# Perceiver block: cross-attention, linear attention and routed expert feed-forward

A Trainium2 kernel in raw Bass, and a series of changes to it. Each change is traced through the code, then its result is given.

The kernel runs five hand-synchronised engine streams over 512 latent rows of width 512, held in `xs` as four tiles of 128 rows. Cross-attention over 8192 keys comes first, in 64 steps, then a linear attention, then a router with four gated experts and a causal convolution. The operands of `project` are split into a high and a low `float32r` part, and it sums three products of them in PSUM. For each normalised or intermediate tile that goes into `xT`, the tensor engine transposes into a bank, `high_xT` copies the high part on the scalar engine and `low_xT` subtracts it on the vector engine. The eight PSUM banks are reused from stage to stage, and order rests on semaphores such as `xnT_psum`, `xh_ready` and `xl_ready`, which count on through all five passes over the tiles.

## The inputs

The reference program's inputs, by name, type and shape:

~~~text
x: float32 [1, 512, 512]
ctx_1024: float32 [1, 8192, 512]
L0_xattn_Wq: float32 [512, 512]
L0_xattn_bq: float32 [512]
L0_xattn_Wk: float32 [512, 512]
L0_xattn_bk: float32 [512]
L0_xattn_Wv: float32 [512, 512]
L0_xattn_bv: float32 [512]
L0_xattn_Wo: float32 [512, 512]
L0_xattn_bo: float32 [512]
L0_attn_W_qkv: float32 [512, 1536]
L0_attn_qn_w: float32 [512]
L0_attn_kn_w: float32 [512]
L0_attn_W_out: float32 [512, 512]
L0_attn_b_out: float32 [512]
L0_ffn_Wr: float32 [512, 8]
L0_ffn_router_bias: float32 [8]
L0_ffn_Wg: float32 [4, 512, 256]
L0_ffn_Wu: float32 [4, 512, 256]
L0_ffn_Wd: float32 [4, 256, 512]
L0_ffn_conv_w: float32 [4, 1, 512]
L0_ffn_conv_b: float32 [512]
~~~

## The kernel

This version passes the check below. Parts that the changes do not touch are left out, as marked.

~~~python
from contextlib import ExitStack
import concourse.bass as bass
from concourse import mybir
ALU = mybir.AluOpType
ACT = mybir.ActivationFunctionType
AX = mybir.AxisListType
F32 = mybir.dt.float32
F32R = mybir.dt.float32r
P = 128
D = 512
C = D // P
T = 512
TT = T // P
KEYS = 8192
KB = 512
NB = KEYS // KB
KC = KB // P
STEPS = NB * TT
GROUP = 2 * TT
GROUPS = STEPS // GROUP
HALF = T // 2
SCALE = float(D // 16) ** -0.5
LN_EPS = 1e-5
RMS_EPS = 1e-6
DEN_EPS = 1e-6
TOP_EPS = 1e-9
DH = 32
HG = P // DH
VW = P + HG
E = 8
EM = 4
HID = 256
IC = HID // P
M = EM * IC
TAPS = 4
WARM = 10
PAD = TAPS - 1
LOWEST = -3.0e38
ARENA = 184
PIECE = C * HID
PIECES = [("g", 0), ("u", 0), ("g", 1), ("u", 1), ("d", 0), ("g", 2), ("u", 2), ("d", 1), ("g", 3), ("u", 3),
          ("d", 2), ("d", 3)]
COLS = {}
NCOLS = 0
for _name, _n in (("bq", C), ("bk", C), ("bv", C), ("qn", C), ("conv_b", C), ("conv_w", C * TAPS), ("wr", C * E)):
    COLS[_name] = NCOLS
    NCOLS += _n
ROWS = {"bo": (0, D), "kn": (D, 2 * D), "b_out": (2 * D, 3 * D), "rb": (3 * D, 3 * D + E)}
NROWS = 3 * D + E
def perceiver_block(nc, x, ctx_t, ctx_n, wq_t, wk_in, wv_t, wo_t, wqkv_in, wout_in, pieces, cols_in, rows_in, out):
    with ExitStack() as stack:
        def sb(name, shape, dt=F32, on=stack):
            return on.enter_context(nc.sbuf_tensor(name, shape, dt))
        def sem(name):
            return stack.enter_context(nc.semaphore(name))
        bank = stack.enter_context(nc.psum_tensor("bank", [P, 8, 512], F32))
        ident = sb("ident", [P, P])
        cols = sb("cols", [P, NCOLS])
        rows = sb("rows", [P, NROWS])
        xs = sb("xs", [P, TT, D])
        xn = sb("xn", [P, TT, D])
# ... lines 62 to 70 left out
        def col(name, i):
            a = COLS[name] + i
            return cols[:, a:a + 1]
        def row(name):
            a, b = ROWS[name]
            return rows[:, a:b]
        def at(kib, name, shape, dt=F32):
            size = 4
            for n in shape[1:]:
                size *= n
            assert kib * 1024 + size <= ARENA * 1024
            return nc.alloc_sbuf_tensor_at(name, shape, dt, offset=base + int(kib * 1024))
        def parts(kib, name, shape):
            size = 4
            for n in shape[1:]:
                size *= n
            return at(kib, name + "_h", shape, F32R), at(kib + size / 1024, name + "_l", shape, F32R)
# ... lines 88 to 107 left out
        def stat(n, width=1):
            return small[:, n * TT:(n + width) * TT]
# ... lines 110 to 125 left out
        def late_stat(a, *dims):
            n = 1
            for d in dims:
                n *= d
            v = late[:, a:a + n]
            names = " ".join("abc"[:len(dims)])
            sizes = {"abc"[i]: dims[i] for i in range(len(dims))}
            return v.rearrange(f"p ({names}) -> p {names}", **sizes) if len(dims) > 1 else v
# ... lines 134 to 187 left out
        xh_ready = sem("xh_ready")
        xl_ready = sem("xl_ready")
        xf_ready = sem("xf_ready")
        q_psum = sem("q_psum")
        qTh_ready = sem("qTh_ready")
# ... lines 193 to 214 left out
        den_done = sem("den_done")
        inv_ready = sem("inv_ready")
        v_psum = sem("v_psum")
        vTh_ready = sem("vTh_ready")
        vTl_ready = sem("vTl_ready")
        y_psum = sem("y_psum")
        x1_ready = sem("x1_ready")
        bout_added = sem("bout_added")
        q2_psum = sem("q2_psum")
        k2_psum = sem("k2_psum")
        v2_psum = sem("v2_psum")
        q_ssq = sem("q_ssq")
        k_ssq = sem("k_ssq")
        ms_ready = sem("ms_ready")
        rms_ready = sem("rms_ready")
        rrms_ready = sem("rrms_ready")
        qs_ready = sem("qs_ready")
        kw_ready = sem("kw_ready")
        k_ready = sem("k_ready")
        v_ready = sem("v_ready")
        qsT_psum = sem("qsT_psum")
        qrT_ready = sem("qrT_ready")
        kv_psum = sem("kv_psum")
        kv_ready = sem("kv_ready")
        la_psum = sem("la_psum")
# ... lines 240 to 242 left out
        z_psum = sem("z_psum")
        x2_ready = sem("x2_ready")
        route_psum = sem("route_psum")
        sig_ready = sem("sig_ready")
        route_step = sem("route_step")
        scoreT_psum = sem("scoreT_psum")
        cw_ready = sem("cw_ready")
        xs_added = sem("xs_added")
        relu_ready = sem("relu_ready")
        conv_step = sem("conv_step")
        conv_ready = sem("conv_ready")
        g_psum = sem("g_psum")
        u_psum = sem("u_psum")
        silu_ready = sem("silu_ready")
        hid_full_ready = sem("hid_full_ready")
# ... lines 258 to 262 left out
        def wait(eng, s, n):
            if isinstance(n, int) and n <= 0:
                return
            eng.wait_ge(s, n)
        def over_steps(eng, step):
            for i in range(GROUP):
                step(i, i)
            with eng.Fori(1, GROUPS - 1) as g:
                for u in range(GROUP):
                    step(g * GROUP + u, u)
            for u in range(GROUP):
                step(STEPS - GROUP + u, u, last=True)
        block = stack.enter_context(nc.Block())
        @block.sync
        def _(sp):
            for t in range(0, TT, 2):
                for n in range(t, t + 2):
                    sp.dma_start(xs[:, n, :], x[n]).then_inc(x_loaded[n], 16)
                for e in range(t, t + 2):
                    sp.dma_start(wq_raw[:, e, :], wq_t[e]).then_inc(wq_loaded[e], 16)
            sp.dma_start(cols[:], cols_in).then_inc(cols_loaded, 16)
            sp.dma_start(wk_raw[:], wk_in).then_inc(wk_loaded, 16)
            for b in range(2):
                sp.dma_start(raw_t[b][:], ctx_t[b]).then_inc(raw_loaded[b], 16)
                sp.dma_start(raw_n[b][:], ctx_n[b]).then_inc(raw_loaded[b], 16)
            sp.dma_start(rows[:], rows_in.partition_broadcast(P)).then_inc(rows_loaded, 16)
            sp.wait_ge(q_psum, 2 * C)
            sp.dma_start(wv_raw[:], wv_t).then_inc(wv_loaded, 16)
# ... lines 291 to 310 left out
        def _(pool):
            pool.memset(ident[:], 0.0).then_inc(ident_ready, 1)
            pool.wait_ge(ident_ready, 1)
            pool.affine_select(out=ident[:], in_=ident[:], compare_op=ALU.not_equal, fill=1.0, base=0,
                               pattern=[[-1, P]], channel_multiplier=1).then_inc(ident_ready, 1)
            for e in range(C):
                pool.wait_ge(wq_high, e + 1)
                pool.tensor_tensor(wq[1][:, e, :], wq_raw[:, e, :], wq[0][:, e, :].bitcast(F32), ALU.subtract).then_inc(wq_ready, 1)
            pool.wait_ge(wk_high, 1)
            pool.tensor_tensor(wk[1][:], wk_raw[:], wk[0][:].bitcast(F32), ALU.subtract).then_inc(wk_ready, 1)
            pool.memset(ones[:], 1.0).then_inc(ones_ready, 1)
            pool.wait_ge(cols_loaded, 16)
            a = COLS["wr"]
            pool.tensor_copy(wr[0][:].rearrange("p c e -> p (c e)"), cols[:, a:a + C * E]).then_inc(wr_high, 1)
            pool.wait_ge(wr_high, 1)
            pool.tensor_tensor(wr[1][:].rearrange("p c e -> p (c e)"), cols[:, a:a + C * E],
                               wr[0][:].rearrange("p c e -> p (c e)").bitcast(F32), ALU.subtract).then_inc(wr_ready, 1)
            pool.wait_ge(xnT_psum, TT)
            pool.memset(acc[:], 0.0).then_inc(acc_cleared, 1)
# ... lines 330 to 356 left out
            def split_piece(n):
                pool.wait_ge(piece_loaded[n % 2], 16 * (n // 2 + 1))
                pool.tensor_copy(piece[n][0][:], piece_raw[n % 2][:]).then_inc(piece_high, 1)
                pool.wait_ge(piece_high, n + 1)
                pool.tensor_tensor(piece[n][1][:], piece_raw[n % 2][:], piece[n][0][:].bitcast(F32),
                                   ALU.subtract).then_inc(piece_ready, 1)
# ... lines 363 to 378 left out
        def terms_with(e, t):
            return e * TT + t + 1 + 2 * min(TT, IC * (e + 1))
        XT_BANKS = (0, 1, 2, 3)
        Q_BANKS = ((4, 5, 6, 7), (0, 1, 2, 3))
        ON_BANKS = (6, 7, 0, 1)
        V_BANKS = ((2, 3, 4, 5), (6, 7, 0, 1))
        Y_BANKS = (2, 3, 4, 5)
        X1_BANKS = (6, 7, 0, 1)
        KQV_BANKS = (2, 3, 4, 5, 6, 7)
        QT_BANKS = (0, 1)
        KV_BANKS = (2, 3, 4, 5)
        LA_BANKS = (6, 0, 2, 4)
        HEAD_BANKS = (6, 7, 0, 1)
        X2_BANKS = (4, 5, 6, 7)
        MASKS = 2 + 2 * HG + E - 1
        @block.scalar
        def _(act):
            def std_of(n):
                t = n % TT
                act.wait_ge(var_ready, n + 1)
                act.activation(std[:, t:t + 1], var[:, t:t + 1], ACT.Sqrt).then_inc(std_ready, 1)
            def high_xT(n, banks):
                t = n % TT
                act.wait_ge(xnT_psum, n + 1)
                act.copy(xT[0][:, :, t * P:(t + 1) * P],
                         bank[:, banks[t], :].rearrange("p (c t) -> p c t", c=C)).then_inc(xh_ready, 1)
            def apply_of(n):
                t = n % TT
                act.wait_ge(shift_ready, n + 1)
                act.activation(xn[:, t, :], xs[:, t, :], ACT.Identity, bias=shift[:, t:t + 1],
                               scale=rstd[:, t:t + 1]).then_inc(xn_ready, 1)
            def high_wq(e):
                act.wait_ge(wq_loaded[e], 16)
                act.copy(wq[0][:, e, :], wq_raw[:, e, :]).then_inc(wq_high, 1)
            std_of(0)
            apply_of(0)
            std_of(1)
            high_xT(0, XT_BANKS)
            apply_of(1)
            std_of(2)
            high_wq(0)
            high_xT(1, XT_BANKS)
            apply_of(2)
            high_wq(1)
            high_xT(2, XT_BANKS)
            std_of(3)
            high_wq(2)
            apply_of(3)
            high_wq(3)
            high_xT(3, XT_BANKS)
            act.wait_ge(wk_loaded, 16)
            act.copy(wk[0][:], wk_raw[:]).then_inc(wk_high, 1)
            def high_block(u):
                src, dst = (raw_t[0], ct[0][0]) if u < 2 else (raw_n[0], cn[0][0])
                v = 2 * (u % 2)
                act.copy(dst[:, v:v + 2, :], src[:, v:v + 2, :]).then_inc(ctxh_ready, 1)
            def high_q(n):
                c, h = n % C, n // C * HALF
                act.wait_ge(q_psum, n + 1)
                act.activation(qT[0][:, c, h:h + HALF], bank[:, Q_BANKS[n // C][c], h:h + HALF], ACT.Identity,
                               bias=col("bq", c)).then_inc(qTh_ready, 1)
            act.wait_ge(cols_loaded, 16)
            for n in range(C):
                high_q(n)
            act.wait_ge(raw_loaded[0], 32)
            for n in range(C):
                high_block(n)
                high_q(C + n)
            for n in range(2 * C):
                c, h = n % C, n // C * HALF
                act.wait_ge(qk_psum, n + 1)
                act.copy(qk[0][:, c, h:h + HALF], bank[:, Q_BANKS[n // C][c], h:h + HALF]).then_inc(qkh_ready, 1)
            def step(i, u, last=False):
                if not (isinstance(i, int) and i == 0):
                    b = (u - 1) % 2
# ... lines 454 to 465 left out
            def next_high(i, t, nb):
                if t == 0:
                    act.wait_ge(raw_loaded[nb], (i + TT - nb * TT) * 4 + 32)
                if t < 2:
                    wait(act, s_done, i - t)
                    act.copy(ct[nb][0][:, 2 * t:2 * t + 2, :], raw_t[nb][:, 2 * t:2 * t + 2, :]).then_inc(ctxh_ready, 1)
                else:
                    v = 2 * (t - 2)
                    wait(act, pv_done, i - t)
                    act.copy(cn[nb][0][:, v:v + 2, :], raw_n[nb][:, v:v + 2, :]).then_inc(ctxh_ready, 1)
            over_steps(act, step)
            step(STEPS, 0, last=True)
            act.wait_ge(wvo_ready, 2)
            high_xT(TT + 0, ON_BANKS)
            high_xT(TT + 1, ON_BANKS)
            next_high(STEPS, 0, 1)
# ... lines 482 to 491 left out
            for t in range(TT):
                if t >= 2:
                    high_xT(2 * TT + t - 2, X1_BANKS)
                std_of(TT + t)
                apply_of(TT + t)
            act.wait_ge(ctxl_ready, (NB + 2) * TT)
            def root(t, s):
                act.wait_ge(ms_ready, 2 * t + s + 1)
                act.activation(rms[:, t, s:s + 1], rms[:, t, s:s + 1], ACT.Sqrt).then_inc(rms_ready, 1)
            def square_of(t, s, done):
                act.wait_ge(done, t + 1)
                wait(act, q_ssq, 2 * t + s)
                act.activation(square[:], bank[:, KQV_BANKS[(3 * t + s) % 6], :], ACT.Square,
                               accum_out=ssq[:, t, s:s + 1]).then_inc(q_ssq, 1)
                root(t, s)
            def queries(t):
                act.wait_ge(qsT_psum, t + 1)
                for c in range(C):
                    ins = act.activation(qrT[:, c, t * P:(t + 1) * P], bank[:, QT_BANKS[t % 2], c * P:(c + 1) * P],
                                         ACT.Relu, scale=col("qn", c))
                ins.then_inc(qrT_ready, 1)
            for t in range(TT):
# ... lines 514 to 521 left out
                if t < 2:
                    high_xT(2 * TT + t + 2, X1_BANKS)
                if t >= 1:
                    queries(t - 1)
            queries(TT - 1)
            for t in range(TT - 1):
                high_xT(3 * TT + t, HEAD_BANKS)
            def whole_xT(t):
                act.wait_ge(xl_ready, 4 * TT + t + 1)
                act.copy(xf[:, :, PAD + t * P:PAD + (t + 1) * P],
                         bank[:, X2_BANKS[t], :].rearrange("p (c t) -> p c t", c=C)).then_inc(xf_ready, 1)
            std_of(2 * TT)
            apply_of(2 * TT)
            high_xT(3 * TT + 3, HEAD_BANKS)
            std_of(2 * TT + 1)
            apply_of(2 * TT + 1)
            high_xT(4 * TT, X2_BANKS)
            std_of(2 * TT + 2)
            high_xT(4 * TT + 1, X2_BANKS)
            apply_of(2 * TT + 2)
            high_xT(4 * TT + 2, X2_BANKS)
            std_of(2 * TT + 3)
            apply_of(2 * TT + 3)
            high_xT(4 * TT + 3, X2_BANKS)
            for t in range(TT):
                whole_xT(t)
            def high_hid(m):
                act.wait_ge(hid_full_ready, m + 1)
                wait(act, down_psum, (m - 2) * TT)
                act.copy(hid[m % 3][0][:], hid_full[m % 2][:]).then_inc(hidh_ready, 1)
            for m in range(M):
                act.wait_ge(g_psum, m + 1)
                wait(act, hid_full_ready, m - 1)
                act.activation(act_g[m % 2][:], bank[:, m % 2, :], ACT.Silu).then_inc(silu_ready, 1)
                if m >= 1:
                    high_hid(m - 1)
                if m == 1:
                    act.wait_ge(route_psum, 1)
                    act.activation(score_rows[:], bank[0:E, 4, :], ACT.Sigmoid).then_inc(sig_ready, 1)
                if 2 <= m < 2 + TT:
                    t = m - 2
# ... lines 563 to 567 left out
        def _(dve):
            lnc = [0]
            def ln_chain(ins):
                ins.then_inc(ln_step, 1)
                lnc[0] += 1
                dve.wait_ge(ln_step, lnc[0])
            def ln_stats(n):
                t = n % TT
                ln_chain(dve.bn_stats(stats[:, t, :], xs[:, t, :]))
                ln_chain(dve.bn_aggr(mv[:, t, :], stats[:, t, :]))
                dve.tensor_scalar(var[:, t:t + 1], mv[:, t, 1:2], LN_EPS, None, ALU.add).then_inc(var_ready, 1)
            def ln_scale(n):
                t = n % TT
                dve.wait_ge(std_ready, n + 1)
                ln_chain(dve.reciprocal(rstd[:, t:t + 1], std[:, t:t + 1]))
                dve.tensor_scalar(shift[:, t:t + 1], mv[:, t, 0:1], rstd[:, t:t + 1], -1.0, ALU.mult,
                                  ALU.mult).then_inc(shift_ready, 1)
            def low_xT(n, banks):
                t = n % TT
                dve.wait_ge(xh_ready, n + 1)
                dve.tensor_tensor(xT[1][:, :, t * P:(t + 1) * P],
                                  bank[:, banks[t], :].rearrange("p (c t) -> p c t", c=C),
                                  xT[0][:, :, t * P:(t + 1) * P].bitcast(F32), ALU.subtract).then_inc(xl_ready, 1)
            def first_stats(t):
                dve.wait_ge(x_loaded[t], 16)
                ln_stats(t)
            first_stats(0)
            ln_scale(0)
            first_stats(1)
            ln_scale(1)
            first_stats(2)
            low_xT(0, XT_BANKS)
            ln_scale(2)
            low_xT(1, XT_BANKS)
            first_stats(3)
            low_xT(2, XT_BANKS)
            ln_scale(3)
            low_xT(3, XT_BANKS)
            def split_low(t, b, q):
                dve.wait_ge(ctxh_ready, q + 1)
                raw, split = (raw_t, ct) if t < 2 else (raw_n, cn)
                v = 2 * (t % 2)
                dve.tensor_tensor(split[b][1][:, v:v + 2, :], raw[b][:, v:v + 2, :],
                                  split[b][0][:, v:v + 2, :].bitcast(F32),
                                  ALU.subtract).then_inc(ctxl_ready, 1)
            dve.wait_ge(cols_loaded, 16)
            def low_q(n):
                c, h = n % C, n // C * HALF
                dve.wait_ge(qTh_ready, n + 1)
                dve.tensor_scalar(qb[:, c, h:h + HALF], bank[:, Q_BANKS[n // C][c], h:h + HALF], col("bq", c),
                                  col("bk", c), ALU.add, ALU.mult).then_inc(qb_step, 1)
                dve.scalar_tensor_tensor(out=qT[1][:, c, h:h + HALF], in0=bank[:, Q_BANKS[n // C][c], h:h + HALF],
                                         scalar=col("bq", c), in1=qT[0][:, c, h:h + HALF].bitcast(F32), op0=ALU.add,
                                         op1=ALU.subtract).then_inc(qTl_ready, 1)
            def low_qk(n):
                c, h = n % C, n // C * HALF
                dve.wait_ge(qkh_ready, n + 1)
                dve.tensor_tensor(qk[1][:, c, h:h + HALF], bank[:, Q_BANKS[n // C][c], h:h + HALF],
                                  qk[0][:, c, h:h + HALF].bitcast(F32), ALU.subtract).then_inc(qkl_ready, 1)
            for n in range(C):
                low_q(n)
# ... lines 629 to 702 left out
            for t in range(TT):
# ... lines 704 to 706 left out
                ln_stats(TT + t)
                ln_scale(TT + t)
                if t >= 2:
                    low_xT(2 * TT + t - 2, X1_BANKS)
            def over_rms(t, s):
                n = 2 * t + s
                dve.wait_ge(q_ssq, n + 1)
                dve.tensor_scalar(rms[:, t, s:s + 1], ssq[:, t, s:s + 1], 1.0 / D, RMS_EPS, ALU.mult,
                                  ALU.add).then_inc(ms_ready, 1)
                dve.wait_ge(rms_ready, n + 1)
                dve.reciprocal(rrms[:, t, s:s + 1], rms[:, t, s:s + 1]).then_inc(rrms_ready, 1)
# ... lines 718 to 731 left out
            for t in range(TT):
                dve.wait_ge(la_psum, t + 1)
                la = bank[:, LA_BANKS[t]:LA_BANKS[t] + 2, 0:2 * VW].rearrange("p b (g w) -> p b g w", g=2)
                dve.tensor_scalar(norm[:, t].rearrange("p (b g) h -> p b g h", b=2), la[:, :, :, P:VW], DEN_EPS, None,
                                  ALU.add).then_inc(norm_ready, 1)
                dve.wait_ge(norm_ready, t + 1)
                dve.reciprocal(rnorm[:, t], norm[:, t]).then_inc(rnorm_ready, 1)
                dve.wait_ge(rnorm_ready, t + 1)
                for b in range(2):
                    ins = dve.tensor_tensor(
                        heads[:, t, b * 2 * P:(b + 1) * 2 * P].rearrange("p (g h e) -> p g h e", g=2, h=HG),
                        la[:, b, :, 0:P].rearrange("p g (h e) -> p g h e", h=HG),
                        rnorm[:, t, 2 * b:2 * b + 2, :].unsqueeze(3).to_broadcast([P, 2, HG, DH]), ALU.mult)
                ins.then_inc(heads_ready, 1)
                if 1 <= t < TT - 1:
                    low_xT(3 * TT + t - 1, HEAD_BANKS)
            for t in range(TT):
                dve.wait_ge(z_psum, t + 1)
                dve.wait_ge(bout_added, t + 1)
                dve.tensor_tensor(xs[:, t, :], xs[:, t, :], bank[:, HEAD_BANKS[t], :], ALU.add).then_inc(x2_ready, 1)
                dve.wait_ge(x2_ready, t + 1)
                ln_stats(2 * TT + t)
                if t < 2:
                    low_xT(3 * TT + 2 + t, HEAD_BANKS)
                else:
                    low_xT(4 * TT + 2 * (t - 2), X2_BANKS)
                ln_scale(2 * TT + t)
                if t == 2:
                    low_xT(4 * TT + 1, X2_BANKS)
            low_xT(4 * TT + 3, X2_BANKS)
            rc = [0]
            def route(ins):
                ins.then_inc(route_step, 1)
                rc[0] += 1
                dve.wait_ge(route_step, rc[0])
            def router():
                dve.wait_ge(scoreT_psum, 1)
                scores = bank[:, 5, 0:TT * E].rearrange("p (t e) -> p t e", t=TT)
                dve.tensor_copy(sig[:], scores).then_inc(route_step, 1)
                rc[0] += 1
                route(dve.tensor_tensor(biased[:], scores, row("rb").unsqueeze(1).to_broadcast([P, TT, E]), ALU.add))
                for t in range(TT):
                    mine = biased[:, t, :].unsqueeze(2).to_broadcast([P, E, E])
                    others = biased[:, t, :].unsqueeze(1).to_broadcast([P, E, E])
                    dve.tensor_tensor(above[:, t], others, mine, ALU.is_gt)
                    ins = dve.tensor_tensor(tied[:, t], others, mine, ALU.is_equal)
                route(ins)
                route(dve.tensor_tensor(tied[:], tied[:], lower[:].unsqueeze(1).to_broadcast([P, TT, E, E]), ALU.mult))
                route(dve.tensor_tensor(above[:], above[:], tied[:], ALU.add))
                route(dve.reduce_sum(rank[:], above[:], AX.X))
                route(dve.scalar_tensor_tensor(out=gate[:], in0=rank[:], scalar=1.5, in1=sig[:], op0=ALU.is_lt, op1=ALU.mult))
                route(dve.reduce_sum(gsum[:], gate[:], AX.X))
                route(dve.tensor_scalar(gsum[:], gsum[:], TOP_EPS, None, ALU.add))
                route(dve.reciprocal(grec[:], gsum[:]))
                dve.tensor_tensor(cw[:], gate[:], grec[:].unsqueeze(2).to_broadcast([P, TT, E]), ALU.mult).then_inc(cw_ready, 1)
                dve.wait_ge(cw_ready, 1)
                route(dve.tensor_tensor(cw_id[:], cw[:, :, 4], cw[:, :, 6], ALU.add))
            def experts(m):
                dve.wait_ge(silu_ready, m + 1)
                dve.wait_ge(u_psum, m + 1)
                wait(dve, hid_ready, m - 1)
                dve.tensor_tensor(hid_full[m % 2][:], act_g[m % 2][:], bank[:, 2 + m % 2, :], ALU.mult).then_inc(hid_full_ready, 1)
            def low_hid(m):
                dve.wait_ge(hidh_ready, m + 1)
                dve.tensor_tensor(hid[m % 3][1][:], hid_full[m % 2][:], hid[m % 3][0][:].bitcast(F32),
                                  ALU.subtract).then_inc(hid_ready, 1)
            terms = [0]
            last_term = [0] * TT
            def add_term(t, in0, scalar):
                wait(dve, xs_added, last_term[t])
                if scalar is None:
                    ins = dve.tensor_tensor(xs[:, t, :], xs[:, t, :], in0, ALU.add)
                else:
                    ins = dve.scalar_tensor_tensor(out=xs[:, t, :], in0=in0, scalar=scalar, in1=xs[:, t, :],
                                                   op0=ALU.mult, op1=ALU.add)
                ins.then_inc(xs_added, 1)
                terms[0] += 1
                last_term[t] = terms[0]
            def add_expert(e):
                for t in range(TT):
                    dve.wait_ge(down_psum, (e * IC + IC - 1) * TT + t + 1)
                    add_term(t, bank[:, 4 + t, :], cw[:, t, e:e + 1])
            convc = [0]
            def conv_chain(ins):
                ins.then_inc(conv_step, 1)
                convc[0] += 1
                dve.wait_ge(conv_step, convc[0])
            dve.wait_ge(pads_ready, 2)
            dve.wait_ge(xf_ready, TT)
            for m in range(M):
                if m >= 4 and m % IC == 0:
# ... lines 823 to 833 left out
                if 2 <= m < 2 + C:
                    c = m - 2
                    def tap(j):
                        return cols[:, COLS["conv_w"] + c * TAPS + j:COLS["conv_w"] + c * TAPS + j + 1]
                    conv_chain(dve.tensor_scalar(conv[:, c, :], xf[:, c, 0:T], tap(0), col("conv_b", c), ALU.mult, ALU.add))
                    for j in range(1, TAPS):
# ... lines 840 to 855 left out
        def _(pe):
            def transpose_tile(src, t, dst):
                for c in range(C):
                    ins = pe.transpose(bank[:, dst, c * P:(c + 1) * P], src[:, t, c * P:(c + 1) * P], ident[:])
                return ins
            def project(dst, lhs, rhs, starts=True, stops=True, cols=slice(0, 512), rows=slice(0, P)):
                n = len(lhs)
                for c in range(n):
                    (a_h, a_l), (b_h, b_l) = lhs[c], rhs[c]
                    for k, (a, b) in enumerate(((a_h, b_h), (a_h, b_l), (a_l, b_h))):
                        ins = pe.matmul(bank[rows, dst, cols], a, b, start=(starts and c == 0 and k == 0),
                                        stop=(stops and c == n - 1 and k == 2))
                return ins
            def cut(w, c, a, b):
                return w[0][:, c, a:b], w[1][:, c, a:b]
            pe.wait_ge(ident_ready, 2)
            for n in range(WARM):
                pe.matmul(bank[:, 7, 0:P], ident[:], ident[:], start=True, stop=True)
            def transpose_x(t):
                pe.wait_ge(xn_ready, t + 1)
                transpose_tile(xn, t, XT_BANKS[t]).then_inc(xnT_psum, 1)
            def q_half(h, e):
                pe.wait_ge(xl_ready, 2 * (h + 1))
                pe.wait_ge(wq_ready, e + 1)
                part = slice(h * HALF, (h + 1) * HALF)
                project(Q_BANKS[h][e], [cut(wq, e, c * P, (c + 1) * P) for c in range(C)],
                        [cut(xT, c, part.start, part.stop) for c in range(C)], cols=part).then_inc(q_psum, 1)
            transpose_x(0)
            transpose_x(1)
            transpose_x(2)
            q_half(0, 0)
            q_half(0, 1)
            transpose_x(3)
            q_half(0, 2)
            q_half(0, 3)
            for e in range(C):
                q_half(1, e)
            pe.wait_ge(wk_ready, 1)
            for h in range(2):
                pe.wait_ge(qTl_ready, (h + 1) * C)
                part = slice(h * HALF, (h + 1) * HALF)
                for c in range(C):
                    project(Q_BANKS[h][c], [cut(wk, e, c * P, (c + 1) * P) for e in range(C)],
                            [cut(qT, e, part.start, part.stop) for e in range(C)], cols=part).then_inc(qk_psum, 1)
            def scores(i, u):
                t, b, m = u % TT, u % 2, (u // TT) % 2
# ... lines 902 to 905 left out
                wait(pe, exp_done, i - 1)
                ins = project(b, [cut(qk, c, t * P, (t + 1) * P) for c in range(C)],
                              [cut(ct[m], c, 0, KB) for c in range(C)])
                ins.then_inc(s_done, 1)
                if isinstance(i, int) and i == 0:
                    pe.wait_ge(qb_step, 2 * C + 2)
                    pe.wait_ge(ones_ready, 1)
                    for n in range(TT):
                        ins = pe.matmul(bank[:, 4, n:n + 1], qb[:, 0, n * P:(n + 1) * P], ones[:], start=True, stop=True)
                    ins.then_inc(keyb_psum, 1)
            def transposes(i, u):
                b = u % 2
                pe.wait_ge(exp_done, i + 1)
                wait(pe, ptl_ready, i - 1)
                for c in range(KC):
                    ins = pe.transpose(bank[:, 2 + b, c * P:(c + 1) * P], probs[b][:, c * P:(c + 1) * P], ident[:])
                ins.then_inc(t_done, 1)
            def weighted_sums(i, u):
                t, b, m = u % TT, u % 2, (u // TT) % 2
                pe.wait_ge(ptl_ready, i + 1)
                if t == 0:
                    pe.wait_ge(ctxl_ready, i + 4)
                wait(pe, acc_done, i - 1)
                ins = project(4 + b, [cut(pt[b], c, 0, P) for c in range(KC)],
                              [cut(cn[m], c, 0, D) for c in range(KC)])
                ins.then_inc(pv_done, 1)
            def step(i, u, last=False):
                if not (isinstance(i, int) and i >= STEPS):
                    scores(i, u)
                if not (isinstance(i, int) and (i < 1 or i > STEPS)):
                    transposes(i - 1, (u - 1) % GROUP)
                if not (isinstance(i, int) and i < 2):
                    weighted_sums(i - 2, (u - 2) % GROUP)
            over_steps(pe, step)
            def transpose_output(t):
                pe.wait_ge(xn_ready, TT + t + 1)
                transpose_tile(acc, t, ON_BANKS[t]).then_inc(xnT_psum, 1)
            def v_half(h, e):
                pe.wait_ge(xl_ready, TT + 2 * (h + 1))
                part = slice(h * HALF, (h + 1) * HALF)
                project(V_BANKS[h][e], [cut(wv, c, e * P, (e + 1) * P) for c in range(C)],
                        [cut(xT, c, part.start, part.stop) for c in range(C)], cols=part).then_inc(v_psum, 1)
            transposes(STEPS - 1, GROUP - 1)
            transpose_output(0)
# ... lines 950 to 962 left out
            def transpose_x1(t):
                pe.wait_ge(xn_ready, 2 * TT + t + 1)
                transpose_tile(xn, t, X1_BANKS[t]).then_inc(xnT_psum, 1)
            for t in range(TT):
# ... lines 967 to 969 left out
                project(Y_BANKS[t], [cut(vT, e, t * P, (t + 1) * P) for e in range(C)],
                        [cut(wo, e, 0, D) for e in range(C)]).then_inc(y_psum, 1)
            transpose_x1(1)
            def transpose_q(t):
                pe.wait_ge(qs_ready, t + 1)
                wait(pe, qrT_ready, t - 1)
                for c in range(C):
                    ins = pe.transpose(bank[:, QT_BANKS[t % 2], c * P:(c + 1) * P], qs[:, t, c * P:(c + 1) * P], ident[:])
                ins.then_inc(qsT_psum, 1)
            pe.wait_ge(ctxl_ready, (NB + 2) * TT)
            for t in range(TT):
                pe.wait_ge(xl_ready, 2 * TT + t + 1)
                for s, (w, done) in enumerate(((wqkv[1], k2_psum), (wqkv[0], q2_psum), (wqkv[2], v2_psum))):
                    n = 3 * t + s
                    if n < 4:
                        pe.wait_ge(x1_ready, n + 1)
                    elif n < 6:
                        pe.wait_ge(xl_ready, 2 * TT + n - 3)
                    if n >= 6:
                        pe.wait_ge((kw_ready, qs_ready, v_ready)[s], t - 1)
                    project(KQV_BANKS[n % 6], [cut(xT, c, t * P, (t + 1) * P) for c in range(C)],
                            [cut(w, c, 0, D) for c in range(C)]).then_inc(done, 1)
                if t < 2:
                    transpose_x1(t + 2)
                if t >= 1:
                    if t == 1:
                        pe.wait_ge(xl_ready, 3 * TT - 1)
                    if t == 2:
                        pe.wait_ge(xl_ready, 3 * TT)
                    transpose_q(t - 1)
            transpose_q(TT - 1)
# ... lines 1001 to 1009 left out
            def linear(t):
                pe.wait_ge(qrT_ready, TT)
                for c in range(C):
                    if t == 0:
                        pe.wait_ge(kv_ready, c + 1)
                    ins = pe.matmul(bank[:, LA_BANKS[t] + c // 2, c % 2 * VW:(c % 2 + 1) * VW],
                                    qrT[:, c, t * P:(t + 1) * P], kv[:, c, :], start=True, stop=True)
                ins.then_inc(la_psum, 1)
            for t in range(TT - 1):
                linear(t)
            def transpose_heads(t):
                pe.wait_ge(heads_ready, t + 1)
                transpose_tile(heads, t, HEAD_BANKS[t]).then_inc(xnT_psum, 1)
            def transpose_x2(t):
                pe.wait_ge(xn_ready, 3 * TT + t + 1)
                transpose_tile(xn, t, X2_BANKS[t]).then_inc(xnT_psum, 1)
            transpose_heads(0)
            linear(TT - 1)
            transpose_heads(1)
            for t in range(TT):
                pe.wait_ge(xl_ready, 3 * TT + t + 1)
                if t == TT - 1:
                    transpose_x2(0)
                    transpose_x2(1)
                project(HEAD_BANKS[t], [cut(xT, c, t * P, (t + 1) * P) for c in range(C)],
                        [cut(wout, c, 0, D) for c in range(C)]).then_inc(z_psum, 1)
                if t < 2:
                    transpose_heads(t + 2)
            def route():
                pe.wait_ge(xf_ready, 1)
                pe.wait_ge(xl_ready, 5 * TT)
                pe.wait_ge(wr_ready, 1)
                project(4, [cut(wr, c, 0, E) for c in range(C)], [cut(xT, c, 0, T) for c in range(C)],
                        rows=slice(0, E)).then_inc(route_psum, 1)
            def expert(kind, e, chunks):
                return [w[:].rearrange("p (c n) -> p c n", c=chunks) for w in piece[order[kind, e]]]
            def gates(m, part=slice(0, T)):
                e, i = m // IC, m % IC
                pe.wait_ge(xl_ready, 4 * TT + part.stop // P)
                pe.wait_ge(piece_ready, order["g", e] + 1)
                wait(pe, silu_ready, m - 1)
                ins = project(m % 2, [cut(expert("g", e, C), c, i * P, (i + 1) * P) for c in range(C)],
                              [cut(xT, c, part.start, part.stop) for c in range(C)], cols=part)
                if part.stop == T:
                    ins.then_inc(g_psum, 1)
            def values(m, part=slice(0, T)):
                e, i = m // IC, m % IC
                pe.wait_ge(piece_ready, order["u", e] + 1)
                wait(pe, hid_full_ready, m - 1)
                ins = project(2 + m % 2, [cut(expert("u", e, C), c, i * P, (i + 1) * P) for c in range(C)],
                              [cut(xT, c, part.start, part.stop) for c in range(C)], cols=part)
                if part.stop == T:
                    ins.then_inc(u_psum, 1)
            def down(m):
                e, i = m // IC, m % IC
                pe.wait_ge(piece_ready, order["d", e] + 1)
                pe.wait_ge(hid_ready, m + 1)
                if m == 0:
                    pe.wait_ge(xf_ready, TT)
                    pe.wait_ge(route_step, 2)
                for t in range(TT):
                    if e > 0 and i == 0:
                        pe.wait_ge(xs_added, terms_with(e - 1, t))
                    project(4 + t, [tuple(h[:, t * P:(t + 1) * P] for h in hid[m % 3])],
                                  [cut(expert("d", e, IC), i, 0, D)], starts=(i == 0),
                            stops=(i == IC - 1)).then_inc(down_psum, 1)
            first, second = slice(0, HALF), slice(HALF, T)
            transpose_x2(2)
            gates(0, first)
            values(0, first)
            transpose_x2(3)
            for m, part in ((1, first), (0, second), (1, second)):
                gates(m, part)
                values(m, part)
            route()
            for m in range(2, M):
                gates(m)
                if m == 2:
                    pe.wait_ge(sig_ready, 1)
                    pe.wait_ge(xf_ready, 2)
                    for t in range(TT):
                        ins = pe.transpose(bank[:, 5, t * E:(t + 1) * E], score_rows[:, t * P:(t + 1) * P], ident[0:E, 0:E])
                    ins.then_inc(scoreT_psum, 1)
                values(m)
                down(m - 2)
            pe.wait_ge(conv_ready, C)
            pe.wait_ge(silu_ready, M)
            pe.wait_ge(hid_full_ready, M)
            for t in range(TT):
                for c in range(C):
                    ins = pe.transpose(bank[:, t, c * P:(c + 1) * P], conv[:, c, t * P:(t + 1) * P], ident[:])
                ins.then_inc(conv_psum, 1)
            down(M - 2)
            down(M - 1)
def kernel(x, ctx_1024, L0_xattn_Wq, L0_xattn_bq, L0_xattn_Wk, L0_xattn_bk, L0_xattn_Wv, L0_xattn_bv, L0_xattn_Wo,
           L0_xattn_bo, L0_attn_W_qkv, L0_attn_qn_w, L0_attn_kn_w, L0_attn_W_out, L0_attn_b_out, L0_ffn_Wr,
# ... lines 1106 to 1109 left out
    def on_partitions(w):
        w = np.asarray(w)
        return np.ascontiguousarray(w.reshape(-1, P, w.shape[-1]).transpose(1, 0, 2))
    def column(v):
        return np.asarray(v).reshape(-1, P).T
# ... lines 1115 to 1137 left out
    args = {name: nc.dram_tensor(name, a.shape, mybir.dt.from_np(a.dtype), kind="ExternalInput").ap()
            for name, a in arrays.items()}
    out = nc.dram_tensor("out", (TT, P, D), F32, kind="ExternalOutput").ap()
# ... lines 1141 to 1144 left out
~~~

## The check

Each version is built for the chip and then run in the instruction-level simulator with its race detector on. The run must end, and the outputs must be finite and agree with the reference within bounds. A version can fail by a data race (a PSUM bank conflict among them), a semaphore race, a deadlock, NaN or inf, wrong values, a read of memory that it has not written, or a refusal by the build. The simulator fills memory that was never written with NaN and refuses most reads of bytes that still belong to an earlier tile.

## Change 1, to the kernel above

~~~diff
--- before.py
+++ after.py
@@ -438,6 +438,8 @@
                 act.activation(qT[0][:, c, h:h + HALF], bank[:, Q_BANKS[n // C][c], h:h + HALF], ACT.Identity,
                                bias=col("bq", c)).then_inc(qTh_ready, 1)
             act.wait_ge(cols_loaded, 16)
+            act.wait_ge(wq_ready, C)
+            act.wait_ge(wk_ready, 1)
             for n in range(C):
                 high_q(n)
             act.wait_ge(raw_loaded[0], 32)
@@ -531,8 +533,8 @@
                 act.copy(xf[:, :, PAD + t * P:PAD + (t + 1) * P],
                          bank[:, X2_BANKS[t], :].rearrange("p (c t) -> p c t", c=C)).then_inc(xf_ready, 1)
             std_of(2 * TT)
+            high_xT(3 * TT + 3, HEAD_BANKS)
             apply_of(2 * TT)
-            high_xT(3 * TT + 3, HEAD_BANKS)
             std_of(2 * TT + 1)
             apply_of(2 * TT + 1)
             high_xT(4 * TT, X2_BANKS)
~~~

The change makes the scalar engine wait on `wq_ready` and `wk_ready` before its `high_q` calls, and runs `high_xT(3 * TT + 3, HEAD_BANKS)` ahead of `apply_of(2 * TT)`. Two things are to be checked: whether `wq_ready` and `wk_ready` reach their counts without anything the scalar engine does later, and whether `transpose_heads(3)` raises `xnT_psum` without needing `apply_of(2 * TT)`.

`high_wq(0)` to `high_wq(3)` and `act.copy(wk[0][:], wk_raw[:])` stand above the new waits on the scalar queue, and they bring `wq_high` to 4 and `wk_high` to 1. Pool's loop waits for `wq_high, e + 1` and raises `wq_ready` once per e, so to 4 = C. It then waits for `wk_high, 1` and raises `wk_ready` to 1. Before that loop it waits only on its own `ident_ready`. Both new waits are met by earlier scalar work.

`high_xT(3 * TT + 3, HEAD_BANKS)` waits for `xnT_psum` 16: twelve from the first three groups, four from `transpose_heads`. `transpose_heads(3)` follows the tensor loop's t = 1 wait for `xl_ready` 14, given by `low_xT(13)` after `high_xT(13)`, which stands above `std_of(2 * TT)`. Its other wait, `heads_ready` 4, comes from the vector heads loop after `linear(TT - 1)`.

It reads `heads`, while `apply_of(2 * TT)` writes `xn`, whose reader `transpose_x2(0)` waits for `xn_ready` 13 in the t = 3 trip. The vector's `ln_scale(2 * TT)` needs `std_of(2 * TT)`, which still comes first. No circle arises.

Verdict: it passes the check.

Result: the version passed the check.

## Change 2, to the kernel above

~~~diff
--- before.py
+++ after.py
@@ -34,6 +34,7 @@
 M = EM * IC
 TAPS = 4
 WARM = 10
+KEEP_WARM = 4
 PAD = TAPS - 1
 LOWEST = -3.0e38
 ARENA = 184
@@ -412,17 +413,17 @@
                 act.copy(wq[0][:, e, :], wq_raw[:, e, :]).then_inc(wq_high, 1)
             std_of(0)
             apply_of(0)
+            high_wq(0)
             std_of(1)
+            apply_of(1)
             high_xT(0, XT_BANKS)
-            apply_of(1)
             std_of(2)
-            high_wq(0)
             high_xT(1, XT_BANKS)
+            high_wq(1)
             apply_of(2)
-            high_wq(1)
-            high_xT(2, XT_BANKS)
             std_of(3)
             high_wq(2)
+            high_xT(2, XT_BANKS)
             apply_of(3)
             high_wq(3)
             high_xT(3, XT_BANKS)
@@ -600,8 +601,8 @@
             ln_scale(2)
             low_xT(1, XT_BANKS)
             first_stats(3)
+            ln_scale(3)
             low_xT(2, XT_BANKS)
-            ln_scale(3)
             low_xT(3, XT_BANKS)
             def split_low(t, b, q):
                 dve.wait_ge(ctxh_ready, q + 1)
@@ -869,8 +870,10 @@
             def cut(w, c, a, b):
                 return w[0][:, c, a:b], w[1][:, c, a:b]
             pe.wait_ge(ident_ready, 2)
-            for n in range(WARM):
-                pe.matmul(bank[:, 7, 0:P], ident[:], ident[:], start=True, stop=True)
+            def warm(products):
+                for n in range(products):
+                    pe.matmul(bank[:, 7, 0:P], ident[:], ident[:], start=True, stop=True)
+            warm(WARM)
             def transpose_x(t):
                 pe.wait_ge(xn_ready, t + 1)
                 transpose_tile(xn, t, XT_BANKS[t]).then_inc(xnT_psum, 1)
@@ -881,9 +884,11 @@
                 project(Q_BANKS[h][e], [cut(wq, e, c * P, (c + 1) * P) for c in range(C)],
                         [cut(xT, c, part.start, part.stop) for c in range(C)], cols=part).then_inc(q_psum, 1)
             transpose_x(0)
+            warm(KEEP_WARM)
             transpose_x(1)
+            warm(KEEP_WARM)
+            q_half(0, 0)
             transpose_x(2)
-            q_half(0, 0)
             q_half(0, 1)
             transpose_x(3)
             q_half(0, 2)
~~~

The change reorders the opening calls on the scalar and vector engines, adds `warm(KEEP_WARM)` products, and issues `q_half(0, 0)` before `transpose_x(2)`. Two things are to be checked: whether the waits of the three reordered engines can all be met without a cycle, and whether bank 7 holds nothing live when the added `warm` products write it.

`apply_of(0)` and `apply_of(1)` need `shift_ready` 1 and 2, which `ln_scale` gives from `std_of(0)` and `std_of(1)`. `transpose_x(0)` and `transpose_x(1)` then bring `xnT_psum` to 2, `high_xT` brings `xh_ready` to 2, and `low_xT` brings `xl_ready` to 2. `q_half(0, 0)` needs that and `wq_ready` 1, which Pool raises after `high_wq(0)`, third on the scalar queue.

`transpose_x(2)` needs `apply_of(2)`, which precedes `high_xT(2)` and whose `ln_scale(2)` waits for `std_ready` 3, behind a `low_xT(0)` that waits for `xh_ready` 1. `q_half(0, 1)` needs `high_wq(1)`. `transpose_x(3)` needs `apply_of(3)`; `ln_scale(3)` waits for `std_of(3)` and now precedes `low_xT(2)`. Each scalar wait is thus fed by work already passed, and no cycle forms.

`warm` writes `bank[:, 7, 0:P]`. `XT_BANKS` are 0 to 3, and `Q_BANKS[0]` first reaches bank 7 in `q_half(0, 3)`, issued after all 10 + 4 + 4 products. Matmuls complete in program order (the Trainium skill, "TensorE: Matmul & The Clock Gate"). Bank 7 is first read by `high_q(3)`, behind `q_psum` 4, so nothing live is overwritten.

Verdict: it passes the check.

Result: the version passed the check.

## Change 3, on top of change 2

~~~diff
--- before.py
+++ after.py
@@ -589,19 +589,16 @@
                 dve.tensor_tensor(xT[1][:, :, t * P:(t + 1) * P],
                                   bank[:, banks[t], :].rearrange("p (c t) -> p c t", c=C),
                                   xT[0][:, :, t * P:(t + 1) * P].bitcast(F32), ALU.subtract).then_inc(xl_ready, 1)
-            def first_stats(t):
+            def first_norm(t):
                 dve.wait_ge(x_loaded[t], 16)
                 ln_stats(t)
-            first_stats(0)
-            ln_scale(0)
-            first_stats(1)
-            ln_scale(1)
-            first_stats(2)
+                ln_scale(t)
+            first_norm(0)
+            first_norm(1)
+            first_norm(2)
             low_xT(0, XT_BANKS)
-            ln_scale(2)
             low_xT(1, XT_BANKS)
-            first_stats(3)
-            ln_scale(3)
+            first_norm(3)
             low_xT(2, XT_BANKS)
             low_xT(3, XT_BANKS)
             def split_low(t, b, q):
@@ -744,7 +741,7 @@
                         la[:, b, :, 0:P].rearrange("p g (h e) -> p g h e", h=HG),
                         rnorm[:, t, 2 * b:2 * b + 2, :].unsqueeze(3).to_broadcast([P, 2, HG, DH]), ALU.mult)
                 ins.then_inc(heads_ready, 1)
-                if 1 <= t < TT - 1:
+                if t >= 1:
                     low_xT(3 * TT + t - 1, HEAD_BANKS)
             for t in range(TT):
                 dve.wait_ge(z_psum, t + 1)
~~~

The change merges `first_stats` and `ln_scale` into `first_norm`, and widens the condition for `low_xT` in the heads loop to `t >= 1`. Two things are to be checked: whether `std_ready` reaches each count that `first_norm` awaits without a later vector instruction, and whether each `low_xT` index from `3 * TT` runs once, so that `xl_ready` counts match the blocks written.

`first_norm(2)` waits for `std_ready` 3. `std_of(2)` follows `apply_of(1)` and `high_xT(0)` on the scalar queue, and these need `shift_ready` 2 and `transpose_x(0)`, both earlier. `first_norm(3)` waits for `std_ready` 4; `std_of(3)` follows `high_xT(1)` and `apply_of(2)`, fed by `transpose_x(1)` and `first_norm(2)`. The first place holds.

In the heads loop t = 1, 2, 3 now call `low_xT` with 12, 13 and 14. The next vector loop still calls `low_xT(3 * TT + 2 + t, HEAD_BANKS)` for t = 0 and 1, which is 14 and 15. Index 14 runs twice.

The first run brings `xl_ready` to 15. That meets the tensor loop's wait `3 * TT + t + 1` at t = 2, so `project(HEAD_BANKS[2], ...)` may write bank 0. The second run reads `HEAD_BANKS[2]`, bank 0; the one tensor count waited for between the two runs is `z_psum` 1, and its `xh_ready` of 15 is already reached. Neither covers the t = 2 product. The vector read of bank 0 and the tensor write to it are unordered, and the rerun also rewrites the `xT[1]` block that the product is reading.

Verdict: it fails with a data race.

Result: the version failed with a data race.

~~~text
PsumBankConflict: PSUM bank conflict (core 0): DVE READ(bank) and the earlier PE WRITE(bank) both use PSUM bank 0, partitions 0-31, and nothing orders them: the earlier instruction is PE instruction #2433 and engine DVE is only synchronized with PE instructions through #2414. Two engines may not access one 2048-byte PSUM bank within the same 32-partition quadrant at the same time, reads included and whether or not their bytes overlap (here partitions 0-127 on PE and 0-127 on DVE): the bank is one single-ported RAM per partition and the hardware does not arbitrate. On trn2 the NEFF runs to completion and NRT reports TRAINIUM_NC_ERROR_TYPE_PSUM_COLLISION (NRT_EXEC_COMPLETED_WITH_ERR, code 1004), a colliding read can return corrupted data and a colliding Activation or DVE write is mostly dropped; measured for every pairing of a PE write, an Activation read or write and a DVE read or write in one block, clean across quadrants and across banks. Order the two with a semaphore wait, or put them on different banks. (neuron-cc's scheduler fences such pairs, in a pass concourse does not run; Tile serializes the accesses to each PSUM bank.)
[cut]
~~~

## Change 4, on top of change 2

~~~diff
--- before.py
+++ after.py
@@ -413,7 +413,6 @@
                 act.copy(wq[0][:, e, :], wq_raw[:, e, :]).then_inc(wq_high, 1)
             std_of(0)
             apply_of(0)
-            high_wq(0)
             std_of(1)
             apply_of(1)
             high_xT(0, XT_BANKS)
@@ -1082,10 +1081,13 @@
             transpose_x2(2)
             gates(0, first)
             values(0, first)
+            pe.wait_ge(x2_ready, TT)
+            gates(1, first)
             transpose_x2(3)
-            for m, part in ((1, first), (0, second), (1, second)):
-                gates(m, part)
-                values(m, part)
+            values(1, first)
+            for m in range(2):
+                gates(m, second)
+                values(m, second)
             route()
             for m in range(2, M):
                 gates(m)
~~~

The change drops the `high_wq(0)` call from the scalar engine's opening, and issues `gates(1, first)` before `transpose_x2(3)` behind a wait on `x2_ready`. Two things are to be checked: whether every slice of `wq[0]` is still written and `wq_high` reaches each count awaited, and whether bank 1 has been read by the vector engine before `gates(1, first)` writes it.

`high_wq(e)` writes `wq[0][:, e, :]` and raises `wq_high` by one. The scalar opening now calls it for e = 1, 2 and 3, so slice 0 gets no value and `wq_high` ends at 3. Pool's loop does not name the slice it waits for: at e = 0 it runs `pool.wait_ge(wq_high, e + 1)`, a wait for 1. The increment of `high_wq(1)` meets it.

Pool then subtracts `wq[0][:, e, :].bitcast(F32)` at e = 0, reading 512 values per partition that `high_wq` never wrote. `q_half(0, 0)` cannot read the slice sooner, since its `wq_ready` 1 is raised by this very subtraction. A second fault lies behind it: at e = 3 Pool waits for `wq_high` 4, which is not reached. The loop meets e = 0 first.

The other place is sound. The addition at t = 3 reads `HEAD_BANKS[3]`, bank 1, and brings `x2_ready` to 4 = TT, so `gates(1, first)` writes bank 1 after that read. The version stops at the unwritten slice of `wq[0]`.

Verdict: it reads memory that it has not written, or goes out of bounds.

Result: the version read memory that it had not written, or went out of bounds.

~~~text
RuntimeError: Attempt to read data for sbuf tensor wq_h_51 (id: 21) accessed memory that's uninitialized
~~~

## Change 5, on top of change 2

~~~diff
--- before.py
+++ after.py
@@ -225,7 +225,6 @@
         k2_psum = sem("k2_psum")
         v2_psum = sem("v2_psum")
         q_ssq = sem("q_ssq")
-        k_ssq = sem("k_ssq")
         ms_ready = sem("ms_ready")
         rms_ready = sem("rms_ready")
         rrms_ready = sem("rrms_ready")
@@ -1082,10 +1081,13 @@
             transpose_x2(2)
             gates(0, first)
             values(0, first)
+            pe.wait_ge(x2_ready, TT)
+            gates(1, first)
             transpose_x2(3)
-            for m, part in ((1, first), (0, second), (1, second)):
-                gates(m, part)
-                values(m, part)
+            values(1, first)
+            for m in range(2):
+                gates(m, second)
+                values(m, second)
             route()
             for m in range(2, M):
                 gates(m)
~~~

The change removes the semaphore `k_ssq`, and issues `gates(1, first)` before `transpose_x2(3)` behind a wait for `x2_ready` to reach `TT`. Two things are to be checked: whether `x2_ready` reaches `TT` without `transpose_x2(3)` and covers the last read of bank 1 before `gates(1, first)` writes it, and whether no instruction increments or waits on `k_ssq`.

`x2_ready` rises once per t, on the addition that reads `bank[:, HEAD_BANKS[t], :]`. The fourth, at t = 3, reads `HEAD_BANKS[3]`, bank 1, so a count of 4 = TT means that read has completed. The `high_xT` and `low_xT` reads of index 15 on bank 1 came earlier, since `project(HEAD_BANKS[3], ...)` waits for `xl_ready` 16.

That addition needs `z_psum` 4, from a product issued before `transpose_x2(2)`. The vector trip t = 2 ahead of it runs `low_xT(4 * TT)` and `low_xT(4 * TT + 1)`, fed by `transpose_x2(0)` and `transpose_x2(1)`, which are issued before that product, and `ln_scale(2 * TT + 2)`, fed by `std_of(2 * TT + 2)`. `transpose_x2(3)` reads a tile normalised only after the t = 3 addition, so the wait cannot depend on it. The second halves still run m = 0 before m = 1, keeping the order of `g_psum` and `u_psum`.

For the squares, `square_of(t, s, done)` waits on and raises `q_ssq` for s = 0 and s = 1 alike, and `over_rms` waits for `q_ssq, n + 1` with n = 2 * t + s. The eight counts of `q_ssq` order keys and queries, and no printed line but its declaration names `k_ssq`.

Verdict: it passes the check.

Result: the version passed the check.
